# A change to a kernel

A Trainium2 kernel in raw Bass. Each change is traced through the code before it is run; then its result is given, and at the end why.

## The inputs

From the reference program:

~~~python
kernel_name = 'mk_adaln_d1_jaxref_r8_cbb38b'
_drawn_inputs = setup_inputs
def setup_inputs(seed: int=0):
    np.random.seed(seed)
    _w = jnp.asarray
    def _L0_attn_setup():
        import jax, jax.numpy as jnp
        import numpy as np
        import math
        D = 128
        H = 16
        HEAD_D = D // H
        T = 256
        B = 4
        key = jax.random.key(seed)
        k1, k2, k3 = jax.random.split(key, 3)
        x = jax.random.normal(k1, (B, T, D), dtype=jnp.float32)
        w_attn = jax.random.normal(k2, (D, D + 2 * HEAD_D), dtype=jnp.float32) * (1.0 / math.sqrt(D))
        w_proj = jax.random.normal(k3, (D, D), dtype=jnp.float32) * (1.0 / math.sqrt(D))
        return {'x': x, 'w_attn': w_attn, 'w_proj': w_proj}
    _L0_attn_in = _L0_attn_setup()
    def _L0_ffn_setup():
        import jax, jax.numpy as jnp
        import numpy as np
        B, S, D, H, E, K = (2, 128, 128, 64, 16, 4)
        HS = 2 * H
        def silu(z):
            return z * jax.nn.sigmoid(z)
        key = jax.random.key(seed)
        ks = jax.random.split(key, 8)
        sc = lambda fan_in: 1.0 / np.sqrt(fan_in)
        x = jax.random.normal(ks[0], (B, S, D), jnp.float32)
        gate_w = jax.random.normal(ks[1], (E, D), jnp.float32) * sc(D)
        ws_in = jax.random.normal(ks[2], (D, HS), jnp.float32) * sc(D)
        vs_in = jax.random.normal(ks[3], (D, HS), jnp.float32) * sc(D)
        ws_out = jax.random.normal(ks[4], (HS, D), jnp.float32) * sc(HS)
        e_win = jax.random.normal(ks[5], (E, D, H), jnp.float32) * sc(D)
        e_vin = jax.random.normal(ks[6], (E, D, H), jnp.float32) * sc(D)
        e_wout = jax.random.normal(ks[7], (E, H, D), jnp.float32) * sc(H)
        return {'x': x, 'gate_w': gate_w, 'ws_in': ws_in, 'vs_in': vs_in, 'ws_out': ws_out, 'e_win': e_win, 'e_vin': e_vin, 'e_wout': e_wout}
    _L0_ffn_in = _L0_ffn_setup()
    _L0_c = _w((lambda *s: np.random.randn(*s).astype(np.float32) * 0.05)(2, 128))
    _L0_wmod = _w((lambda *s: np.random.randn(*s).astype(np.float32) * 0.05)(128, 6 * 128) * 128 ** (-0.5))
    _d = {'L0_attn_x': _L0_attn_in['x'], 'L0_attn_w_attn': _L0_attn_in['w_attn'], 'L0_attn_w_proj': _L0_attn_in['w_proj'], 'L0_ffn_gate_w': _L0_ffn_in['gate_w'], 'L0_ffn_ws_in': _L0_ffn_in['ws_in'], 'L0_ffn_vs_in': _L0_ffn_in['vs_in'], 'L0_ffn_ws_out': _L0_ffn_in['ws_out'], 'L0_ffn_e_win': _L0_ffn_in['e_win'], 'L0_ffn_e_vin': _L0_ffn_in['e_vin'], 'L0_ffn_e_wout': _L0_ffn_in['e_wout'], 'L0_c': _L0_c, 'L0_wmod': _L0_wmod}
    _x0 = _d['L0_attn_x']
    _d['L0_attn_x'] = jax.random.normal(jax.random.fold_in(jax.random.key(seed), 1), (2, 1024, 128), dtype=_x0.dtype)
    del _x0
    return _d
def setup_inputs(seed=0):
    import zlib
    import numpy as np
    out = dict(_drawn_inputs(seed))
    spreads = {}
    factors = {}
    for name, (base, spread) in spreads.items():
        noise = np.random.default_rng([zlib.crc32(name.encode()), seed]).standard_normal(out[name].shape)
        drawn = base * np.exp(spread * noise) if base else spread * noise
        out[name] = jnp.asarray(drawn.astype(out[name].dtype))
    for name, factor in factors.items():
        out[name] = (out[name] * factor).astype(out[name].dtype)
    return out
~~~

## The kernel

This version passes the check below. Parts that the changes do not touch are left out, as marked.

~~~python
import concourse.bass as bass
from concourse import mybir
from contextlib import ExitStack
def adaln_attention_moe_kernel(nc, x_d, w_attn_d, w_proj_d, gate_d, ws_in_d, vs_in_d, ws_out_d,
                               e_win_d, e_vin_d, e_wout_d, c_d, wmod_d, out_d):
    f32, bf16, f32r = mybir.dt.float32, mybir.dt.bfloat16, mybir.dt.float32r
    ALU, ACT, AX = mybir.AluOpType, mybir.ActivationFunctionType, mybir.AxisListType
    B, T, D = x_d.shape
    P = 128
    HD = (w_attn_d.shape[1] - D) // 2
    H = D // HD
    E, _, F = e_win_d.shape
    TOPK = 4
    TB = T // P
    NU = B * TB
    CH = 4 * P
    NC = B * T // CH
    CB = T // CH
    G = 4
    HG = H // G
    GORDER = (0, 2, 1, 3)
    SCALE = float(HD) ** -0.5
    EPS = 1e-5
    LOW = -3.0e38
    NS, NM, NPB = 3, 3, 3
    FC = E * F // P
    EC = P // F
    Q = 64
    HH = H // 2
    NPAIR = HH // 2
    PRODUCTS = ((0, 2), (0, 1), (1, 1), (0, 0), (1, 0), (2, 0))
    KROWS = len(PRODUCTS) * HD
    MROWS, SROWS = 2 * KROWS, 2 * KROWS + 4
    LO_ROWS, MID_ROWS = HD, 3 * HD
    CHUNKS = [c for half in range(CB) for c in range(half, NC, CB)]
    LAST = CHUNKS[-1]
    order = [u for c in CHUNKS for u in (range(4 * c + 3, 4 * c - 1, -1) if c == LAST else range(4 * c, 4 * c + 4))]
    place = {u: p for p, u in enumerate(order)}
    turn_of = {c: i for i, c in enumerate(CHUNKS)}
    jobs = []
    for u in order:
# ... lines 42 to 54 left out
    STEP = 0.87
    MAX_LEAD, MAX_RATE = 9.0, 0.74
    SPACE = {"shift": 1.3, "oT": 1.7, "yT": 1.2, "proj": 1.4, "h2": 1.6, "route": 1.3, "combT": 1.3, "turn": 1.5,
             "hT": 1.6, "q0": 2.6, "q1": 2.6, "k": 2.6, "v": 1.2, "gated": 0.0}
    RANK = ("shift", "proj", "yT", "oT", "hT", "q0", "q1", "k", "v", "h2", "route", "combT", "turn", "down")
# ... lines 60 to 107 left out
    def emit(x):
        plan.append(x)
        then(x)
    def maxes():
        while vins and vins[0][0] <= st["now"]:
            emit(vins.pop(0)[1])
        while st["job"] < len(jobs) and st["spent"] <= st["now"] * MAX_RATE + MAX_LEAD:
            one_max()
    def one_max():
        j = st["job"]
        st["job"] += 1
        st["spent"] += 0.07 + 0.565 * jobs[j][5] * jobs[j][7] / CH
        plan.append(("max", j))
        if j == last_job[jobs[j][0]]:
            emit(("split_max", jobs[j][0]))
# ... lines 123 to 146 left out
    def step(cost):
        st["now"] += cost
        maxes()
        others()
    c0, c1 = CHUNKS[0], CHUNKS[1]
# ... lines 152 to 157 left out
    def through_shift(u):
        while st["job"] <= last_job[u]:
            one_max()
        while ("shift", u) not in plan:
            x = next(x for x in smalls if x[1] == ("shift", u))
            smalls.remove(x)
            emit(x[1])
# ... lines 165 to 206 left out
    at, use, uses = {}, {}, [0] * 4
# ... lines 208 to 218 left out
    q_no = {x[1]: n for n, x in enumerate(x for x in plan if x[0] == "q0")}
# ... lines 220 to 223 left out
    with ctx:
        def sb(name, shape, dt):
            return ctx.enter_context(nc.sbuf_tensor(name, shape, dt))
        def sem(name):
            return ctx.enter_context(nc.semaphore(name))
        xs = sb("xs", [P, NU, D], f32)
        xn = sb("xn", [P, 2, 4, D], f32)
        hT = sb("hT", [P, NC, CH], f32)
        w_attn = sb("w_attn", [P, D + 2 * HD], f32)
# ... lines 233 to 245 left out
        wk = sb("wk", [P, P], f32)
        rowno, colno = sb("rowno", [P, 1], f32), sb("colno", [P, Q, 2], f32)
        has_mid, has_lo, is_one = sb("has_mid", [P, 1], f32), sb("has_lo", [P, 1], f32), sb("is_one", [P, 1], f32)
        k_hi_part = sb("k_hi_part", [P, CH], bf16)
        k_rest = sb("k_rest", [P, CH], f32)
        k_mid_part = sb("k_mid_part", [P, CH], bf16)
# ... lines 252 to 258 left out
        mv = sb("mv", [P, NU, 2], f32)
        neg_half = sb("neg_half", [P, 4], f32)
        rstd = sb("rstd", [P, NU], f32)
        qp = [sb(f"qp{i}", [Q, 2, CH, 2], bf16) for i in range(3)]
        q_left = sb("q_left", [Q, CH, 2], f32)
        qa = sb("qa", [P, B, NPAIR, 2 * T], bf16)
        k_all = sb("k_all", [P, CH], bf16)
        ka = sb("ka", [P, 2, B, T], bf16)
        in_group = sb("in_group", [P, 4], f32)
        va = sb("va", [P, NU, 32], f32)
        mn = sb("mn", [P, 2, 2, 2, 2, NPAIR], f32)
        shift = sb("shift", [P, 2, 4, 2, NPAIR], bf16)
        shiftT = sb("shiftT", [32, 2, P], bf16)
        pr = sb("pr", [P, NPB, G, CH], f32)
        osb = sb("osb", [P, 2, CH], f32)
        rec = sb("rec", [P, 2, H], f32)
        y = sb("y", [P, 2, D], f32)
        yT = sb("yT", [P, 2, P], f32)
        ident = sb("ident", [P, P], f32)
        identb = sb("identb", [P, P], bf16)
        onehot = sb("onehot", [P, Q, 2], bf16)
        tri = sb("tri", [P, Q], bf16)
        SENT = E + TOPK
        eg = sb("eg", [P, NU, SENT], f32)
        rest = sb("rest", [P, 4, SENT], f32)
        top = sb("top", [P, 4, 8], f32)
        tsum = sb("tsum", [P, 2, 4], f32)
        fT = sb("fT", [P, CH], f32)
        res = sb("res", [P, 2, 4, D], f32)
        comb_d = nc.dram_tensor("comb_rows", [NC, E, CH], f32, kind="Internal").ap()
        bank = [ctx.enter_context(nc.psum_tensor(f"bank{i}", [P, CH], f32)) for i in range(8)]
        s_bank, m_bank, o_bank = bank[0:NS], bank[NS:NS + NM], bank[6]
        small = [bank[7], o_bank, bank[1], bank[2]]
        x_in = [sem(f"x_in{c}") for c in range(NC)]
        w_attn_in, w_proj_in, c_in, wmod_in, gate_in = (sem("w_attn_in"), sem("w_proj_in"), sem("c_in"), sem("wmod_in"),
                                                        sem("gate_in"))
        q_in = [sem(f"q_in{c}") for c in range(NC)]
        shift_in = [sem(f"shift_in{u}") for u in range(NU)]
        consts, wk_ready, rows_ready, cleared = sem("consts"), sem("wk_ready"), sem("rows_ready"), sem("cleared")
        tri_ready, picker_ready = sem("tri_ready"), sem("picker_ready")
        dve, pool = sem("dve"), sem("pool")
        stats_ready, rstd_ready, xn_ready = sem("stats_ready"), sem("rstd_ready"), sem("xn_ready")
        c_exp, csil_ready, gs_ready, projg_ready = sem("c_exp"), sem("csil_ready"), sem("gs_ready"), sem("projg_ready")
        small_ready = [sem(f"small_ready{i}") for i in range(4)]
        small_read = [sem(f"small_read{i}") for i in range(4)]
        q_hi, k_hi, q_parts, k_mid, k_left, k_done = (
            sem("q_hi"), sem("k_hi"), sem("q_parts"), sem("k_mid"), sem("k_left"),
            sem("k_done"))
        s_ready, s_read, m_ready, m_read = sem("s_ready"), sem("s_read"), sem("m_ready"), sem("m_read")
        max_split, masked = sem("max_split"), sem("masked")
        pv_done, evac_done = sem("pv_done"), sem("evac_done")
        x1_stats, share_ready, sent_ready = sem("x1_stats"), sem("share_ready"), sem("sent_ready")
        w_in, up_split, h2_parts = sem("w_in"), sem("up_split"), sem("h2_parts")
# ... lines 312 to 314 left out
        out_sent = [sem(f"out_sent{c}") for c in range(NC)]
        block = ctx.enter_context(nc.Block())
        @block.sync
        def _(sp):
            xv = x_d.rearrange("b (t p) d -> p (b t) d", p=P)
            sp.dma_start(xs[:, 4 * c0:4 * c0 + 4, :], xv[:, 4 * c0:4 * c0 + 4, :]).then_inc(x_in[c0], 16)
            sp.dma_start(w_attn[:, :], w_attn_d).then_inc(w_attn_in, 16)
            for c in CHUNKS[1:]:
                sp.dma_start(xs[:, 4 * c:4 * c + 4, :], xv[:, 4 * c:4 * c + 4, :]).then_inc(x_in[c], 16)
            sp.dma_start(gate_w[:, :], gate_d).then_inc(gate_in, 16)
            sp.dma_start(w_proj[:, :], w_proj_d).then_inc(w_proj_in, 16)
            for x in plan:
                kind = x[0]
                if kind == "q_rest" and x[2]:
                    c = x[1]
                    b, t0 = c // CB, c % CB * CH
                    sp.wait_ge(q_hi, 2 * q_no[c] + 2)
                    for i in range(3):
                        if i == 1:
                            sp.wait_ge(q_parts, q_no[c] + 1)
                        for n in range(len(PRODUCTS)):
                            if PRODUCTS[n][0] == i:
                                for hf in range(2):
                                    r = KROWS * hf + n * HD
                                    sp.dma_start(qa[r:r + HD, b, :, 2 * t0:2 * t0 + 2 * CH],
                                                 qp[i][32 * hf:32 * hf + 32, q_no[c] % 2, :, :]).then_inc(q_in[c], 16)
                elif kind == "fetch":
                    for i, w_d in enumerate((e_win_d, e_vin_d)):
                        sp.dma_start(sl[:, 2 * i:2 * i + 2, :].rearrange("p s (e f) -> p (s e) f", f=F),
                                     w_d.rearrange("e d f -> d e f")).then_inc(w_in, 16)
                    sp.dma_start(w_out[:, 1:, :], e_wout_d.rearrange("(c s) f d -> (s f) c d", s=EC)).then_inc(w_in, 16)
                    sp.dma_start(sl[:, 4, 0:P], ws_in_d).then_inc(w_in, 16)
                    sp.dma_start(sl[:, 4, P:2 * P], vs_in_d).then_inc(w_in, 16)
                    sp.dma_start(w_out[:, 0, :], ws_out_d).then_inc(w_in, 16)
                elif kind == "shift":
                    u = x[1]
                    b, t = u // TB, u % TB
                    sp.wait_ge(small_read[at[x]], use[x] + 1)
                    for hf in range(2):
                        for a in range(2):
                            r, s = MROWS + 2 * hf, 8 * (2 * hf + a)
                            q0 = 2 * (t * P + Q * a)
                            sp.dma_start(qa[r:r + 2, b, :, q0:q0 + 2 * Q],
                                         shiftT[s:s + 8, place[u] % 2, :]).then_inc(shift_in[u], 16)
                elif kind == "combT" and x[1] != LAST:
                    c = x[1]
                    sp.wait_ge(small_read[at[x]], use[x] + 1)
                    sp.dma_start(comb_d[c], combT[:, turn_of[c] % 2, :]).then_inc(comb_out[c], 16)
                elif kind == "spread":
                    c = x[1]
                    sp.wait_ge(comb_out[c], 16)
                    if turn_of[c]:
                        sp.wait_ge(gated_up, FC * turn_of[c])
                    rows = comb_d[c].rearrange("(f s) t -> s f t", s=EC)
                    for s in range(EC):
                        sp.dma_start(comb_wide[F * s:F * s + F, :, :],
                                     rows[s].unsqueeze(0).broadcast_to([F, FC, CH])).then_inc(comb_in[c], 16)
                elif kind == "turn":
                    c = x[1]
                    ov = out_d.rearrange("b (t p) d -> p (b t) d", p=P)
                    sp.wait_ge(small_read[at[x]], use[x] + 1)
                    sp.dma_start(ov[:, 4 * c:4 * c + 4, :], res[:, turn_of[c] % 2, :, :]).then_inc(out_sent[c], 16)
            for c in range(NC):
                sp.wait_ge(out_sent[c], 16)
        @block.gpsimd
        def _(gp):
            steps = [0]
            def own(ins):
                steps[0] += 1
                ins.then_inc(pool, 1)
                gp.wait_ge(pool, steps[0])
            def split(hi, lo, whole, done):
                own(gp.tensor_copy(hi, whole))
                gp.tensor_tensor(lo, whole, hi, ALU.subtract).then_inc(done, 1)
            gp.iota(rowno[:, :], pattern=[[0, 1]], base=0, channel_multiplier=1,
                    allow_small_or_imprecise_dtypes=True).then_inc(rows_ready, 1)
            gp.memset(wk[:, :], 0.0).then_inc(cleared, 1)
            gp.memset(neg_half[:, :], -0.5).then_inc(pool, 1)
            steps[0] += 1
            own(gp.memset(ident[:, :], 0.0))
            gp.affine_select(out=ident[:, :], in_=ident[:, :], compare_op=ALU.not_equal, fill=1.0, base=0,
                             pattern=[[-1, P]], channel_multiplier=1).then_inc(consts, 1)
            for x in plan:
                kind = x[0]
                if kind in ("norm", "norm2"):
# ... lines 400 to 403 left out
                    else:
                        gp.wait_ge(x1_stats, 4 * turn_of[c] + 4)
                    own(gp.tensor_scalar(rstd[:, us], mv[:, us, 1], EPS, None, ALU.add))
                    gp.tensor_tensor(rstd[:, us], rstd[:, us], neg_half[:, :], ALU.pow).then_inc(rstd_ready, 1)
                    k = norm_no[x]
                    if x not in (("norm", c0), ("norm2", LAST)):
# ... lines 410 to 413 left out
                        for i in range(4):
                            u = 4 * c + i
                            ins = gp.tensor_scalar(xn[:, k % 2, i, :], xs[:, u, :], mv[:, u, 0:1], rstd[:, u:u + 1],
                                                   ALU.subtract, ALU.mult)
                        ins.then_inc(xn_ready, 1)
                    if x == ("norm", c0):
                        gp.iota(colno[:, :, :], pattern=[[1, Q], [0, 2]], base=0, channel_multiplier=0,
                                allow_small_or_imprecise_dtypes=True).then_inc(rows_ready, 1)
                        own(gp.memset(va[:, :, :], 0.0))
                        gp.memset(va[:, :, HD:HD + 1], 1.0).then_inc(cleared, 1)
                        gp.wait_ge(consts, 1)
                        gp.tensor_copy(identb[:, :], ident[:, :]).then_inc(consts, 1)
                        own(gp.tensor_scalar(in_group[:, 2:3], rowno[:, :], float(MROWS), None, ALU.is_ge))
                        own(gp.tensor_scalar(in_group[:, 3:4], rowno[:, :], float(MROWS + 2), None, ALU.is_lt))
                        own(gp.tensor_tensor(in_group[:, 2:3], in_group[:, 2:3], in_group[:, 3:4], ALU.mult))
                        own(gp.tensor_scalar(in_group[:, 3:4], rowno[:, :], float(KROWS), None, ALU.is_lt))
                        own(gp.tensor_tensor(in_group[:, 0:1], in_group[:, 2:3], in_group[:, 3:4], ALU.add))
                        gp.tensor_scalar(in_group[:, 1:2], in_group[:, 0:1], -1.0, 1.0, ALU.mult, ALU.add
                                         ).then_inc(rows_ready, 1)
                elif kind == "cond":
                    gp.wait_ge(small_read[at[x]], use[x] + 1)
                    own(gp.tensor_scalar(mod[:, 4, :], mod[:, 4, :], 1.0, None, ALU.add))
                    own(gp.tensor_scalar(gs[:, 1, :], mod[:, 5, :], 0.0, 2.0, ALU.is_ge, ALU.mult))
                    own(gp.tensor_scalar(gs[:, 1, :], gs[:, 1, :], -1.0, None, ALU.add))
                    own(gp.tensor_tensor(gs[:, 0, :], mod[:, 5, :], gs[:, 1, :], ALU.mult))
                    own(gp.tensor_scalar(gs[:, 0, :], gs[:, 0, :], 0.25, None, ALU.max))
                    gp.tensor_tensor(gs[:, 0, :], gs[:, 0, :], gs[:, 1, :], ALU.mult).then_inc(gs_ready, 1)
                elif kind == "gates":
                    gp.wait_ge(small_read[at[x]], use[x] + 1)
                    own(gp.tensor_scalar(gw[:, 1, :, :], gw[:, 0, :, :], 0.0, 2.0, ALU.is_ge, ALU.mult))
                    own(gp.tensor_scalar(gw[:, 1, :, :], gw[:, 1, :, :], -1.0, None, ALU.add))
                    own(gp.tensor_tensor(gw[:, 0, :, :], gw[:, 0, :, :], gw[:, 1, :, :], ALU.mult))
# ... lines 446 to 448 left out
                    gp.tensor_tensor(w_projg[:, :, :], gw[:, 0, :, :], w_proj[:, :].unsqueeze(1).broadcast_to([P, B, D]),
                                     ALU.mult).then_inc(projg_ready, 1)
                elif kind == "q_rest" and x[1] != c0 and x[2]:
                    c = x[1]
                    k = q_no[c]
                    gp.wait_ge(small_read[at["q0", c]], use["q0", c] + 1)
                    gp.wait_ge(small_read[at["q1", c]], use["q1", c] + 1)
                    own(gp.tensor_copy(qp[1][:, k % 2, :, :], q_left[:, :, :]))
                    gp.tensor_tensor(qp[2][:, k % 2, :, :], q_left[:, :, :], qp[1][:, k % 2, :, :], ALU.subtract
                                     ).then_inc(q_parts, 1)
                elif kind == "k_mid" and x[1] != c0:
                    c = x[1]
                    gp.wait_ge(k_mid, q_no[c] + 1)
                    gp.wait_ge(k_done, q_no[c])
                    gp.tensor_tensor(k_all[:, :], k_rest[:, :], k_mid_part[:, :], ALU.subtract).then_inc(k_left, 1)
                elif kind == "picker":
                    gp.memset(eg[:, :, E:SENT], -1.0).then_inc(pool, 1)
                    steps[0] += 1
                    own(gp.memset(picker[:, :, :], 0.0))
                    for i in range(1, TOPK):
                        ins = gp.memset(eg[:, :, E + i:E + i + 1], -1.0 - i)
# ... lines 470 to 481 left out
                elif kind == "h2_split":
# ... lines 483 to 485 left out
                    if turn_of[c] >= 2:
                        gp.wait_ge(m_ready, in_m["vin", CHUNKS[turn_of[c] - 2], FC] + 1)
                    split(hT_parts[:, k, 0, :], hT_parts[:, k, 1, :], hT[:, c, :], h2_parts)
                elif kind == "gate":
                    c, f = x[1:]
                    gp.wait_ge(comb_in[c], 32)
                    gp.wait_ge(s_read, in_s["hin", c, f] + 1)
                    gp.tensor_tensor(sl[:, f, :], sl[:, f, :], comb_wide[:, f - 1, :], ALU.mult).then_inc(gated_up, 1)
                elif kind == "scores":
                    n, g = x[1:]
# ... lines 496 to 503 left out
        def _(act):
            act.dma_start(cT[:, :], c_d.rearrange("b d -> d b"), allow_slow_non_contiguous=True).then_inc(c_in, 16)
            act.dma_start(wmod[:, :, :], wmod_d.rearrange("k (j d) -> k j d", j=6)).then_inc(wmod_in, 16)
            for x in plan:
# ... lines 508 to 522 left out
                elif kind in ("q0", "q1"):
# ... lines 524 to 526 left out
                    if k >= 2:
                        act.wait_ge(q_in[CHUNKS[k - 2]], 12 * 16)
                    act.activation(qp[0][:, k % 2, :, int(kind[1])], small[at[x]][0:Q, :], ACT.Copy).then_inc(q_hi, 1)
                elif kind == "k":
                    c = x[1]
                    k = q_no[c]
                    act.wait_ge(small_ready[at[x]], use[x] + 1)
                    act.wait_ge(rows_ready, 4)
                    if k:
                        act.wait_ge(small_read[at["k", CHUNKS[k - 1]]], use["k", CHUNKS[k - 1]] + 1)
                    act.activation(k_hi_part[:, :], small[at[x]][:, :], ACT.Copy, scale=has_mid[:, :]).then_inc(k_hi, 1)
                elif kind == "k_mid":
                    c = x[1]
                    k = q_no[c]
                    act.wait_ge(small_read[at["k", c]], use["k", c] + 1)
                    if k:
                        act.wait_ge(k_left, k)
                    act.activation(k_mid_part[:, :], k_rest[:, :], ACT.Copy, scale=has_lo[:, :]).then_inc(k_mid, 1)
                elif kind == "shift":
                    u = x[1]
# ... lines 547 to 582 left out
                elif kind == "combT":
                    c = x[1]
                    act.wait_ge(small_ready[at[x]], use[x] + 1)
                    if turn_of[c] >= 2:
                        act.wait_ge(comb_out[CHUNKS[turn_of[c] - 2]], 16)
                    act.activation(combT[:, turn_of[c] % 2, :], small[at[x]][0:E, :], ACT.Copy).then_inc(small_read[at[x]], 1)
                elif kind == "gated":
                    c = x[1]
                    d = ("down", c)
                    act.wait_ge(small_ready[at[d]], use[d] + 1)
                    act.activation(fT[:, :], small[at[d]][:, :], ACT.Copy, scale=gs[:, 0, c // CB:c // CB + 1]
                                   ).then_inc(small_read[at[d]], 1)
        @block.vector
        def _(v):
            steps = [0]
            def own(ins):
                steps[0] += 1
                ins.then_inc(dve, 1)
                v.wait_ge(dve, steps[0])
            for x in plan:
                kind = x[0]
                if kind == "stats":
                    c = x[1]
                    v.wait_ge(x_in[c], 16)
                    for u in range(4 * c, 4 * c + 4):
                        steps[0] += 1
                        v.bn_stats(stat6[:, u, :], xs[:, u, :]).then_inc(dve, 1)
                    v.wait_ge(dve, steps[0])
                    for u in range(4 * c, 4 * c + 4):
# ... lines 612 to 624 left out
                elif kind == "silu":
# ... lines 626 to 628 left out
                    own(v.tensor_tensor(csil[:, 3, :], cT[:, :], csil[:, 2, :], ALU.mult))
                    v.tensor_copy(csil_wide[:, :, :], csil[:, 3, :].unsqueeze(2).broadcast_to([P, B, P])
                                  ).then_inc(csil_ready, 1)
                elif kind == "cond":
                    v.wait_ge(w_attn_in, 16)
                    for s in range(2):
                        for hf in range(2):
                            ins = v.tensor_copy(
                                wq[:, Q * s + 32 * hf:Q * s + 32 * hf + 32].rearrange("p (d r) -> p d r", r=NPAIR),
                                w_attn[:, 64 * hf:64 * hf + 64].rearrange("p (r s d) -> p s d r", s=2, d=HD)[:, s])
                    ins.then_inc(wk_ready, 1)
                    v.wait_ge(cleared, 1)
                    v.tensor_copy(wk[:, 0:MROWS].rearrange("p (x d) -> p x d", d=HD),
                                  w_attn[:, D:D + HD].unsqueeze(1).broadcast_to([P, MROWS // HD, HD])
                                  ).then_inc(wk_ready, 1)
                    v.wait_ge(small_ready[at[x]], use[x] + 1)
                    own(v.tensor_copy(mod[:, :, :], small[at[x]][:, 0:6 * B].rearrange("p (j b) -> p j b", b=B)))
                    v.tensor_scalar(mod[:, 1, :], mod[:, 1, :], 1.0, None, ALU.add).then_inc(small_read[at[x]], 1)
                    v.wait_ge(rows_ready, 2)
                    v.tensor_scalar(onehot[:, :, :], colno[:, :, :], rowno[:, 0:1], None, ALU.is_equal)
                    v.tensor_scalar(tri[:, :], colno[:, :, 0], rowno[:, 0:1], LOW, ALU.is_gt, ALU.mult).then_inc(tri_ready, 1)
                    v.wait_ge(rows_ready, 3)
                    v.wait_ge(tri_ready, 1)
                    own(v.tensor_scalar(has_mid[:, :], rowno[:, :], float(KROWS), -float(KROWS), ALU.is_ge, ALU.mult))
                    own(v.tensor_tensor(rowno[:, :], rowno[:, :], has_mid[:, :], ALU.add))
                    v.tensor_scalar(has_mid[:, :], rowno[:, :], float(MID_ROWS), None, ALU.is_lt)
                    v.tensor_scalar(has_lo[:, :], rowno[:, :], float(LO_ROWS), None, ALU.is_lt)
                    v.tensor_scalar(is_one[:, :], rowno[:, :], float(KROWS), None, ALU.is_ge).then_inc(rows_ready, 1)
                elif kind == "gates":
                    v.wait_ge(small_ready[at[x]], use[x] + 1)
                    v.tensor_copy(gateT[:, :], small[at[x]][:, B * D:B * D + E])
                    v.tensor_copy(gw[:, 0, :, :], small[at[x]][:, 0:B * D].rearrange("p (b d) -> p b d", b=B)
                                  ).then_inc(small_read[at[x]], 1)
                elif kind == "q_rest":
# ... lines 663 to 670 left out
                    if c == c0 and s:
                        v.wait_ge(small_read[at["q0", c]], use["q0", c] + 1)
                        v.wait_ge(small_read[at[q]], use[q] + 1)
                        own(v.tensor_copy(qp[1][:, k % 2, :, :], q_left[:, :, :]))
                        v.tensor_tensor(qp[2][:, k % 2, :, :], q_left[:, :, :], qp[1][:, k % 2, :, :], ALU.subtract
                                        ).then_inc(q_parts, 1)
                elif kind == "k_rest":
                    c = x[1]
                    k = q_no[c]
                    v.wait_ge(k_hi, k + 1)
                    if k:
                        v.wait_ge(k_left, k)
                    v.scalar_tensor_tensor(k_rest[:, :], small[at["k", c]][:, :], is_one[:, :], k_hi_part[:, :],
                                           ALU.add, ALU.subtract).then_inc(small_read[at["k", c]], 1)
                elif kind == "k_mid" and x[1] == c0:
                    v.wait_ge(k_mid, 1)
                    v.tensor_tensor(k_all[:, :], k_rest[:, :], k_mid_part[:, :], ALU.subtract).then_inc(k_left, 1)
                elif kind == "k_set":
                    c = x[1]
                    b, t0 = c // CB, c % CB * CH
                    v.wait_ge(k_left, q_no[c] + 1)
                    for hf in range(2):
                        ins = v.tensor_scalar(ka[:, hf, b, t0:t0 + CH], k_all[:, :], in_group[:, hf:hf + 1], None, ALU.mult)
                    ins.then_inc(k_done, 1)
                elif kind == "v":
                    c = x[1]
                    v.wait_ge(small_ready[at[x]], use[x] + 1)
                    v.wait_ge(cleared, 2)
                    v.tensor_copy(va[:, 4 * c:4 * c + 4, 0:HD], small[at[x]][:, 0:4 * HD].rearrange("p (t d) -> p t d", d=HD)
                                  ).then_inc(small_read[at[x]], 1)
                elif kind == "max":
                    u, a, part, hf, r, n, k0, w, m = jobs[x[1]]
                    k = in_m[x]
                    v.wait_ge(m_ready, k + 1)
                    if x[1] and jobs[x[1] - 1][0] != u and place[u] >= 2:
                        v.wait_ge(max_split, place[u] - 1)
                    v.tensor_reduce(mn[:, place[u] % 2, part, hf, a, r:r + n],
                                    m_bank[k % NM][:, 0:n * w].rearrange("p (n w) -> p n w", w=w), AX.X, ALU.max, negate=True
                                    ).then_inc(m_read, 1)
                elif kind == "split_max":
# ... lines 711 to 719 left out
                    own(v.tensor_copy(shift[:, s, :, 0, :], whole))
                    v.tensor_tensor(shift[:, s, :, 1, :], whole, shift[:, s, :, 0, :], ALU.subtract).then_inc(max_split, 1)
                elif kind == "oT":
                    u = x[1]
# ... lines 724 to 731 left out
                    v.tensor_tensor(y[:, p, :].rearrange("p (g h d) -> p h g d", h=HG, g=G), o[:, :, :, 0:HD],
                                    r.unsqueeze(3).broadcast_to([P, HG, G, HD]), ALU.mult).then_inc(small_read[at[x]], 1)
                elif kind == "proj":
                    u = x[1]
                    v.wait_ge(small_ready[at[x]], use[x] + 1)
                    v.tensor_tensor(xs[:, u, :], xs[:, u, :], small[at[x]][:, 0:D], ALU.add).then_inc(small_read[at[x]], 1)
                    v.wait_ge(small_read[at[x]], use[x] + 1)
                    own(v.bn_stats(stat6[:, u, :], xs[:, u, :]))
                    v.bn_aggr(mv[:, u, :], stat6[:, u, :]).then_inc(x1_stats, 1)
                elif kind == "pick":
# ... lines 742 to 760 left out
                    v.tensor_tensor(eg[:, us, 0:E], rest[:, :, 0:E], tsum[:, 1, :].unsqueeze(2).broadcast_to([P, 4, E]),
                                    ALU.mult).then_inc(share_ready, 1)
                elif kind == "comb":
                    c, f = x[1:]
                    k = in_m[x]
                    v.wait_ge(s_read, in_s["hin", c, f] + 1)
                    v.wait_ge(m_ready, k + 1)
                    v.tensor_tensor(sl[:, f, :], sl[:, f, :], m_bank[k % NM][:, :], ALU.mult).then_inc(m_read, 1)
                elif kind == "vin":
                    c, f = x[1:]
# ... lines 771 to 775 left out
                    else:
                        v.wait_ge(gated_up, gate_no["gate", c, f] + 1)
                    v.wait_ge(m_ready, k + 1)
                    v.tensor_tensor(sl[:, f, :], sl[:, f, :], m_bank[k % NM][:, :], ALU.mult).then_inc(m_read, 1)
                elif kind == "turn":
                    c = x[1]
                    p = turn_of[c]
                    v.wait_ge(small_ready[at[x]], use[x] + 1)
                    if p >= 2:
                        v.wait_ge(out_sent[CHUNKS[p - 2]], 16)
                    v.tensor_tensor(res[:, p % 2, :, :], small[at[x]][:, :].rearrange("p (t d) -> p t d", d=D),
                                    xs[:, 4 * c:4 * c + 4, :], ALU.add).then_inc(small_read[at[x]], 1)
        @block.tensor
        def _(pe):
            def mm(out, lhsT, rhs, start=True, stop=True):
                return pe.matmul(out, lhsT, rhs, start=start, stop=stop, skip_group_check=True)
            def small_free(x):
                if use[x]:
                    pe.wait_ge(small_read[at[x]], use[x])
            PARTS = ((0, 0), (1, 0), (0, 1))
            pe.wait_ge(consts, 1)
            for x in plan:
# ... lines 798 to 820 left out
                elif kind in ("q0", "q1"):
# ... lines 822 to 824 left out
                    pe.wait_ge(wk_ready, 1)
                    mm(small[at[x]][0:Q, :], wq[:, Q * s:Q * s + Q], hT[:, c, :]).then_inc(small_ready[at[x]], 1)
                elif kind == "k":
                    c = x[1]
                    pe.wait_ge(wk_ready, 2)
                    small_free(x)
                    mm(small[at[x]][:, :], wk[:, :], hT[:, c, :]).then_inc(small_ready[at[x]], 1)
                elif kind == "v":
                    c = x[1]
# ... lines 834 to 837 left out
                elif kind == "max":
# ... lines 839 to 841 left out
                    if x[1] == 0:
                        pe.wait_ge(tri_ready, 1)
                    if x[1] == 0 or jobs[x[1] - 1][0] // 4 != u // 4:
                        pe.wait_ge(q_in[u // 4], 12 * 16)
                        pe.wait_ge(k_done, q_no[u // 4] + 1)
                    if k >= NM:
                        pe.wait_ge(m_read, k - NM + 1)
                    to = m_bank[k % NM][:, 0:n * w].rearrange("p (n w) -> p n w", w=w)
                    q0 = t * P + Q * a
                    for i in range(n):
                        ins = mm(to[:, i, :], qa[0:MROWS, b, r + i, 2 * q0:2 * q0 + 2 * Q],
                                 ka[0:MROWS, hf, b, k0:k0 + w], stop=not m)
                    if m:
                        ins = mm(to[:, :, w - Q:w], onehot[:, :, :].rearrange("p q s -> p (q s)"),
                                 tri[:, :].unsqueeze(1).broadcast_to([P, n, Q]), start=False)
                    ins.then_inc(m_ready, 1)
                elif kind == "shift":
                    u = x[1]
                    pe.wait_ge(max_split, split_no[u] + 1)
                    pe.wait_ge(consts, 2)
                    small_free(x)
# ... lines 863 to 881 left out
                elif kind == "hin":
                    c, f = x[1:]
                    k = in_s[x]
                    pe.wait_ge(up_split, 3)
                    pe.wait_ge(h2_parts, turn_of[c] + 1)
                    pe.wait_ge(s_read, k - NS + 1)
                    for n, (i, j) in enumerate(PARTS):
# ... lines 889 to 899 left out
                elif kind == "comb":
# ... lines 901 to 904 left out
                    pe.wait_ge(m_read, k - NM + 1)
                    mm(m_bank[k % NM][:, :], picker[:, f - 1, :], combT[:, turn_of[c] % 2, :]).then_inc(m_ready, 1)
                elif kind == "down":
                    c, f = x[1:]
# ... lines 909 to 944 left out
                elif kind == "proj":
# ... lines 946 to 948 left out
                    small_free(x)
                    mm(small[at[x]][:, 0:D], yT[:, place[u] % 2, :], w_projg[:, u // TB, :]).then_inc(small_ready[at[x]], 1)
                elif kind == "route":
                    c = x[1]
# ... lines 953 to 958 left out
                elif kind == "combT":
                    c = x[1]
                    pe.wait_ge(share_ready, turn_of[c] + 1)
                    small_free(x)
                    for i in range(4):
# ... lines 964 to 972 left out
_INS = ["L0_attn_x", "L0_attn_w_attn", "L0_attn_w_proj", "L0_ffn_gate_w", "L0_ffn_ws_in", "L0_ffn_vs_in",
        "L0_ffn_ws_out", "L0_ffn_e_win", "L0_ffn_e_vin", "L0_ffn_e_wout", "L0_c", "L0_wmod"]
def kernel(**inputs):
# ... lines 976 to 981 left out
    for name in _INS:
        a = _np.ascontiguousarray(inputs[name])
        arrays[f"in_{name}"] = a
        args.append(nc.dram_tensor(f"in_{name}", a.shape, _mybir.dt.from_np(a.dtype), kind="ExternalInput").ap())
    x = inputs["L0_attn_x"]
    args.append(nc.dram_tensor("out_x", x.shape, _mybir.dt.float32, kind="ExternalOutput").ap())
# ... lines 988 to 991 left out
~~~

## The check

Each version is built for the chip and then run in the instruction-level simulator with its race detector on. The run must end, and the outputs must be finite and agree with the reference within bounds. A version can fail by a data race, a semaphore race, a deadlock, NaN or inf, wrong values, a read of memory that it has not written, or a refusal by the build. The simulator fills memory that was never written with NaN and refuses most reads of bytes that still belong to an earlier tile. The race detector takes semaphore waits and drains, with what follows from them, as order. Queue order serves between TensorE's matmuls and transposes, except in the row-tile case below; on another engine it does not order a compute instruction's write after an earlier compute instruction's read, whatever the distance. It also counts as data races, when nothing orders them, two engines on one PSUM bank and 32-partition quadrant, reads included; two matmuls from different row tiles of one tiling mode into one bank and quadrant; and two Pool instructions in which different Q7 cores both read or both write the same 16 partitions, the cores being counted from each operand's start partition. A wait on an engine's compute instruction covers its earlier compute instructions. Most reads of SBUF or PSUM bytes last written under another tensor's name are refused, padding included.

## Change 1, to the kernel above

~~~diff
--- before.py
+++ after.py
@@ -30,7 +30,7 @@
     NPAIR = HH // 2
     PRODUCTS = ((0, 2), (0, 1), (1, 1), (0, 0), (1, 0), (2, 0))
     KROWS = len(PRODUCTS) * HD
-    MROWS, SROWS = 2 * KROWS, 2 * KROWS + 4
+    SROWS = Q + KROWS + 2
     LO_ROWS, MID_ROWS = HD, 3 * HD
     CHUNKS = [c for half in range(CB) for c in range(half, NC, CB)]
     LAST = CHUNKS[-1]
@@ -262,7 +262,7 @@
         qp = [sb(f"qp{i}", [Q, 2, CH, 2], bf16) for i in range(3)]
         q_left = sb("q_left", [Q, CH, 2], f32)
         qa = sb("qa", [P, B, NPAIR, 2 * T], bf16)
-        k_all = sb("k_all", [P, CH], bf16)
+        k_all = sb("k_all", [P, B, T], bf16)
         ka = sb("ka", [P, 2, B, T], bf16)
         in_group = sb("in_group", [P, 4], f32)
         va = sb("va", [P, NU, 32], f32)
@@ -284,7 +284,6 @@
         top = sb("top", [P, 4, 8], f32)
         tsum = sb("tsum", [P, 2, 4], f32)
         fT = sb("fT", [P, CH], f32)
-        res = sb("res", [P, 2, 4, D], f32)
         comb_d = nc.dram_tensor("comb_rows", [NC, E, CH], f32, kind="Internal").ap()
         bank = [ctx.enter_context(nc.psum_tensor(f"bank{i}", [P, CH], f32)) for i in range(8)]
         s_bank, m_bank, o_bank = bank[0:NS], bank[NS:NS + NM], bank[6]
@@ -295,6 +294,7 @@
         q_in = [sem(f"q_in{c}") for c in range(NC)]
         shift_in = [sem(f"shift_in{u}") for u in range(NU)]
         consts, wk_ready, rows_ready, cleared = sem("consts"), sem("wk_ready"), sem("rows_ready"), sem("cleared")
+        qa_cleared = sem("qa_cleared")
         tri_ready, picker_ready = sem("tri_ready"), sem("picker_ready")
         dve, pool = sem("dve"), sem("pool")
         stats_ready, rstd_ready, xn_ready = sem("stats_ready"), sem("rstd_ready"), sem("xn_ready")
@@ -329,13 +329,14 @@
                     c = x[1]
                     b, t0 = c // CB, c % CB * CH
                     sp.wait_ge(q_hi, 2 * q_no[c] + 2)
+                    sp.wait_ge(qa_cleared, 1)
                     for i in range(3):
                         if i == 1:
                             sp.wait_ge(q_parts, q_no[c] + 1)
                         for n in range(len(PRODUCTS)):
                             if PRODUCTS[n][0] == i:
                                 for hf in range(2):
-                                    r = KROWS * hf + n * HD
+                                    r = Q * hf + n * HD
                                     sp.dma_start(qa[r:r + HD, b, :, 2 * t0:2 * t0 + 2 * CH],
                                                  qp[i][32 * hf:32 * hf + 32, q_no[c] % 2, :, :]).then_inc(q_in[c], 16)
                 elif kind == "fetch":
@@ -352,7 +353,7 @@
                     sp.wait_ge(small_read[at[x]], use[x] + 1)
                     for hf in range(2):
                         for a in range(2):
-                            r, s = MROWS + 2 * hf, 8 * (2 * hf + a)
+                            r, s = Q * hf + KROWS, 8 * (2 * hf + a)
                             q0 = 2 * (t * P + Q * a)
                             sp.dma_start(qa[r:r + 2, b, :, q0:q0 + 2 * Q],
                                          shiftT[s:s + 8, place[u] % 2, :]).then_inc(shift_in[u], 16)
@@ -373,7 +374,7 @@
                     c = x[1]
                     ov = out_d.rearrange("b (t p) d -> p (b t) d", p=P)
                     sp.wait_ge(small_read[at[x]], use[x] + 1)
-                    sp.dma_start(ov[:, 4 * c:4 * c + 4, :], res[:, turn_of[c] % 2, :, :]).then_inc(out_sent[c], 16)
+                    sp.dma_start(ov[:, 4 * c:4 * c + 4, :], xs[:, 4 * c:4 * c + 4, :]).then_inc(out_sent[c], 16)
             for c in range(NC):
                 sp.wait_ge(out_sent[c], 16)
         @block.gpsimd
@@ -423,13 +424,8 @@
                         gp.memset(va[:, :, HD:HD + 1], 1.0).then_inc(cleared, 1)
                         gp.wait_ge(consts, 1)
                         gp.tensor_copy(identb[:, :], ident[:, :]).then_inc(consts, 1)
-                        own(gp.tensor_scalar(in_group[:, 2:3], rowno[:, :], float(MROWS), None, ALU.is_ge))
-                        own(gp.tensor_scalar(in_group[:, 3:4], rowno[:, :], float(MROWS + 2), None, ALU.is_lt))
-                        own(gp.tensor_tensor(in_group[:, 2:3], in_group[:, 2:3], in_group[:, 3:4], ALU.mult))
-                        own(gp.tensor_scalar(in_group[:, 3:4], rowno[:, :], float(KROWS), None, ALU.is_lt))
-                        own(gp.tensor_tensor(in_group[:, 0:1], in_group[:, 2:3], in_group[:, 3:4], ALU.add))
-                        gp.tensor_scalar(in_group[:, 1:2], in_group[:, 0:1], -1.0, 1.0, ALU.mult, ALU.add
-                                         ).then_inc(rows_ready, 1)
+                        gp.tensor_scalar(in_group[:, 0:1], rowno[:, :], float(KROWS + 2), None, ALU.is_lt)
+                        gp.tensor_scalar(in_group[:, 1:2], rowno[:, :], float(Q), None, ALU.is_ge).then_inc(rows_ready, 1)
                 elif kind == "cond":
                     gp.wait_ge(small_read[at[x]], use[x] + 1)
                     own(gp.tensor_scalar(mod[:, 4, :], mod[:, 4, :], 1.0, None, ALU.add))
@@ -459,8 +455,8 @@
                 elif kind == "k_mid" and x[1] != c0:
                     c = x[1]
                     gp.wait_ge(k_mid, q_no[c] + 1)
-                    gp.wait_ge(k_done, q_no[c])
-                    gp.tensor_tensor(k_all[:, :], k_rest[:, :], k_mid_part[:, :], ALU.subtract).then_inc(k_left, 1)
+                    b, t0 = c // CB, c % CB * CH
+                    gp.tensor_tensor(k_all[:, b, t0:t0 + CH], k_rest[:, :], k_mid_part[:, :], ALU.subtract).then_inc(k_left, 1)
                 elif kind == "picker":
                     gp.memset(eg[:, :, E:SENT], -1.0).then_inc(pool, 1)
                     steps[0] += 1
@@ -599,6 +595,7 @@
                 steps[0] += 1
                 ins.then_inc(dve, 1)
                 v.wait_ge(dve, steps[0])
+            v.memset(qa[32:64, :, :, :], 0.0).then_inc(qa_cleared, 1)
             for x in plan:
                 kind = x[0]
                 if kind == "stats":
@@ -638,19 +635,17 @@
                                 w_attn[:, 64 * hf:64 * hf + 64].rearrange("p (r s d) -> p s d r", s=2, d=HD)[:, s])
                     ins.then_inc(wk_ready, 1)
                     v.wait_ge(cleared, 1)
-                    v.tensor_copy(wk[:, 0:MROWS].rearrange("p (x d) -> p x d", d=HD),
-                                  w_attn[:, D:D + HD].unsqueeze(1).broadcast_to([P, MROWS // HD, HD])
+                    v.tensor_copy(wk[:, :].rearrange("p (f x d) -> p f x d", f=2, d=HD)[:, :, 0:len(PRODUCTS), :],
+                                  w_attn[:, D:D + HD].unsqueeze(1).unsqueeze(1).broadcast_to([P, 2, len(PRODUCTS), HD])
                                   ).then_inc(wk_ready, 1)
                     v.wait_ge(small_ready[at[x]], use[x] + 1)
                     own(v.tensor_copy(mod[:, :, :], small[at[x]][:, 0:6 * B].rearrange("p (j b) -> p j b", b=B)))
                     v.tensor_scalar(mod[:, 1, :], mod[:, 1, :], 1.0, None, ALU.add).then_inc(small_read[at[x]], 1)
-                    v.wait_ge(rows_ready, 2)
+                    v.wait_ge(rows_ready, 3)
+                    own(v.tensor_scalar(has_mid[:, :], rowno[:, :], float(Q), -float(Q), ALU.is_ge, ALU.mult))
+                    own(v.tensor_tensor(rowno[:, :], rowno[:, :], has_mid[:, :], ALU.add))
                     v.tensor_scalar(onehot[:, :, :], colno[:, :, :], rowno[:, 0:1], None, ALU.is_equal)
                     v.tensor_scalar(tri[:, :], colno[:, :, 0], rowno[:, 0:1], LOW, ALU.is_gt, ALU.mult).then_inc(tri_ready, 1)
-                    v.wait_ge(rows_ready, 3)
-                    v.wait_ge(tri_ready, 1)
-                    own(v.tensor_scalar(has_mid[:, :], rowno[:, :], float(KROWS), -float(KROWS), ALU.is_ge, ALU.mult))
-                    own(v.tensor_tensor(rowno[:, :], rowno[:, :], has_mid[:, :], ALU.add))
                     v.tensor_scalar(has_mid[:, :], rowno[:, :], float(MID_ROWS), None, ALU.is_lt)
                     v.tensor_scalar(has_lo[:, :], rowno[:, :], float(LO_ROWS), None, ALU.is_lt)
                     v.tensor_scalar(is_one[:, :], rowno[:, :], float(KROWS), None, ALU.is_ge).then_inc(rows_ready, 1)
@@ -684,13 +679,14 @@
                                            ALU.add, ALU.subtract).then_inc(small_read[at["k", c]], 1)
                 elif kind == "k_mid" and x[1] == c0:
                     v.wait_ge(k_mid, 1)
-                    v.tensor_tensor(k_all[:, :], k_rest[:, :], k_mid_part[:, :], ALU.subtract).then_inc(k_left, 1)
+                    b, t0 = c0 // CB, c0 % CB * CH
+                    v.tensor_tensor(k_all[:, b, t0:t0 + CH], k_rest[:, :], k_mid_part[:, :], ALU.subtract).then_inc(k_left, 1)
                 elif kind == "k_set":
                     c = x[1]
                     b, t0 = c // CB, c % CB * CH
                     v.wait_ge(k_left, q_no[c] + 1)
                     for hf in range(2):
-                        ins = v.tensor_scalar(ka[:, hf, b, t0:t0 + CH], k_all[:, :], in_group[:, hf:hf + 1], None, ALU.mult)
+                        ins = v.tensor_scalar(ka[:, hf, b, t0:t0 + CH], k_all[:, b, t0:t0 + CH], in_group[:, hf:hf + 1], None, ALU.mult)
                     ins.then_inc(k_done, 1)
                 elif kind == "v":
                     c = x[1]
@@ -779,11 +775,8 @@
                     v.tensor_tensor(sl[:, f, :], sl[:, f, :], m_bank[k % NM][:, :], ALU.mult).then_inc(m_read, 1)
                 elif kind == "turn":
                     c = x[1]
-                    p = turn_of[c]
                     v.wait_ge(small_ready[at[x]], use[x] + 1)
-                    if p >= 2:
-                        v.wait_ge(out_sent[CHUNKS[p - 2]], 16)
-                    v.tensor_tensor(res[:, p % 2, :, :], small[at[x]][:, :].rearrange("p (t d) -> p t d", d=D),
+                    v.tensor_tensor(xs[:, 4 * c:4 * c + 4, :], small[at[x]][:, :].rearrange("p (t d) -> p t d", d=D),
                                     xs[:, 4 * c:4 * c + 4, :], ALU.add).then_inc(small_read[at[x]], 1)
         @block.tensor
         def _(pe):
@@ -849,11 +842,11 @@
                     to = m_bank[k % NM][:, 0:n * w].rearrange("p (n w) -> p n w", w=w)
                     q0 = t * P + Q * a
                     for i in range(n):
-                        ins = mm(to[:, i, :], qa[0:MROWS, b, r + i, 2 * q0:2 * q0 + 2 * Q],
-                                 ka[0:MROWS, hf, b, k0:k0 + w], stop=not m)
+                        ins = mm(to[:, i, :], qa[Q * hf:Q * hf + KROWS, b, r + i, 2 * q0:2 * q0 + 2 * Q],
+                                 k_all[Q * hf:Q * hf + KROWS, b, k0:k0 + w], stop=not m)
                     if m:
-                        ins = mm(to[:, :, w - Q:w], onehot[:, :, :].rearrange("p q s -> p (q s)"),
-                                 tri[:, :].unsqueeze(1).broadcast_to([P, n, Q]), start=False)
+                        ins = mm(to[:, :, w - Q:w], onehot[Q * hf:Q * hf + Q, :, :].rearrange("p q s -> p (q s)"),
+                                 tri[Q * hf:Q * hf + Q, :].unsqueeze(1).broadcast_to([Q, n, Q]), start=False)
                     ins.then_inc(m_ready, 1)
                 elif kind == "shift":
                     u = x[1]
~~~

### Trace

1. Hunks in order.
- a. `MROWS` removed; `SROWS` goes from 100 to 64+48+2 = 114.
- b. `k_all` grows to [P, B, T] bf16; `res` removed; new semaphore `qa_cleared`.
- c. SP: waits `qa_cleared`; q rows move to `Q*hf + n*HD` (0-47, 64-111); shift rows move to 48-49 and 112-113; the output DMA reads `xs`.
- d. Pool: `in_group` becomes two compares; `k_mid` writes a chunk slice of `k_all` and drops `wait_ge(k_done, ...)`.
- e. DVE: new `memset(qa[32:64])`; `wk` copy in two groups of 48 columns; `rowno` folded by 64 before `onehot` and `tri`; the waits `rows_ready, 2` and `tri_ready, 1` go; `k_all` slices; `turn` adds into `xs` in place.
- f. PE `max`: operands become partitions `Q*hf .. Q*hf+48` of `qa` and `k_all`; the mask matmul uses 64 partitions from `Q*hf`. Output stays `m_bank[k % 3]`, banks 3-5.

2. Constants. D=128, HD=8, H=16, KROWS=48, Q=64, NPAIR=4, CH=512, NC=4, CB=2, CHUNKS=[0,2,1,3]. `MROWS` has no printed use left. The scores matmul that presumably reads `SROWS` is left out, as are the `jobs` list and `then`/`others`; their lines are not guessed at.

3. Space. `k_all` goes from 1024 to 4096 bytes (+3072); `res` frees 2·4·128·4 = 4096. Net -1024 bytes per partition.

4. Who writes `qa` rows 0-113? Rows 0-47 and 64-111: q DMAs, 6 products × 2 halves = 12, matching `12 * 16`. Rows 48-49 and 112-113: shift DMAs. Rows 50-63: only the memset. The memset covers partitions 32-63, one aligned quadrant of SBUF, all columns. It overlaps q rows 32-47; `sp.wait_ge(qa_cleared, 1)` precedes those DMAs. Shift DMAs into 48-49 come later on SP: a shift needs `max_split`, which needs `m_ready`, which needs `q_in`, so they are issued after that wait. PE sees the memset through `q_in`. Every row up to 113 is written and ordered.

5. `qa_cleared` has one increment and waits for 1 only; nothing is ambiguous. The memset is first on DVE, waits on nothing and does not touch `steps[0]`. Its neighbour `bn_stats` touches other tensors.

6. `wk`. The view `p (f x d)` with f=2, d=8 gives x=8; `0:6` fills columns 0-47 and 64-111; the rest stay zero from the Pool memset, ordered by `v.wait_ge(cleared, 1)`. Source shape [P,2,6,8] matches. K rows land on 0-47 and 64-111, facing the q rows.

7. `rowno` and Pool. Pool increments `rows_ready` three times: `rowno` iota, `colno` iota, last `in_group` instruction. Between the first iota and the new reads of `rowno` stand `own(gp.memset(ident...))` and other own waits, which cover it. The two `in_group` writes hit columns 0 and 1, partitions from 0, same cores. The first has no increment, but a wait on the second covers it. DVE overwrites `rowno` only after `v.wait_ge(rows_ready, 3)`; value 4 comes from DVE itself later. Closed by that wait.

8. Does dropping `v.wait_ge(tri_ready, 1)` matter? It ordered the write of `rowno` after the reads by `onehot` and `tri`. The write now comes first, under `own`. `has_mid` is read by `own(v.tensor_tensor(rowno, rowno, has_mid))` and rewritten after that wait. Both hazards are covered by the second `own`.

9. Values. `rowno` = p mod 64. `has_mid`: rows <24; `has_lo`: rows <8; `is_one`: rows 48-63 and 112-127. So `k_all` is 1 on 48-63, where `wk` is zero. `in_group[:,0]` keeps p<50, `in_group[:,1]` keeps p≥64. For hf=0, `ka` holds K on 0-47 and ones on 48-49. For hf=1 it holds K on 64-111, ones from 112; rows to 113 are in range. Rows 50-63 are 0×0. `onehot[64:128]` and `tri[64:128]` repeat rows 0-63, which the new slices need. Before, rows 64-127 of `onehot` were zero, so the mask sum is unchanged.

10. Dropped `gp.wait_ge(k_done, q_no[c])`. It guarded reuse of one buffer. Slices now: c=0 → b0, 0:512; c=2 → b1, 0:512; c=1 → b0, 512:1024; c=3 → b1, 512:1024. Each is written once. `k_set` reads after `k_left`. PE reads `k_all` after `pe.wait_ge(k_done, q_no+1)`, which follows from `k_left`; `k_done` is incremented by DVE alone, so earlier chunks are covered. `k_rest` and `k_mid_part` reuse stays under the `k_left` waits.

11. `turn` in place. Output and second input are the same pattern. Earlier readers of `xs[c]` include `norm2` (on Pool, except for `LAST`) and DVE `bn_stats` in `proj`. `small_ready` for `turn` follows the FFN of chunk c, which hangs on `h2_parts`, `hT`, `xn_ready`; the middle of that chain is left out. The `bn_stats` is under `own`. The DMA waits `small_read`. Nothing printed writes `xs[c]` after. No fault shown.

12. New PE operands. `lhsT` = `qa[0:48]` or `qa[64:112]`, 128 columns; `rhs` starts on the same partition. The Trainium skill, "TensorE: Matmul & The Clock Gate", states that the row tile follows the operands' start partition, at 0/32/64/96; 0 and 64 are legal. Score and mask matmuls of one job both start at `Q*hf`, with K=48 and K=64, so one row position per job and one bank per job.

13. Do the two row tiles meet in a bank? Before, every max matmul started at partition 0. Now hf=0 jobs run at row 0 and hf=1 jobs at row 64, each writing all 128 partitions of `m_bank[k % 3]`. The Trainium skill, "PSUM — Partial Sum Buffer", states that different row tiles must not access one bank together, and the check withdraws queue order across them. Run: k=0,1,2 use banks 3,4,5, distinct. k=3 reuses bank 3 after `pe.wait_ge(m_read, 1)`. That increment is on the reduce of job 0, which waited `m_ready ≥ 1`, set on the last matmul of job 0 and covering its earlier ones. A middle k waits `m_read ≥ k-2`, the reduce of use k-3, same bank. The last job does likewise. `comb` carries the same wait. The semaphore chain orders every reuse, whichever hf.

14. Do neighbours in other banks rely on queue order? Max jobs read `qa` rows 0-47 or 64-111 while shift DMAs write 48-49 and 112-113: disjoint. Max writes only banks 3-5, which `small` (7, 6, 1, 2) and `s_bank` (0-2) do not share. Within a job, the mask matmul with `start=False` follows same-row matmuls; its flags are untouched by the diff. `ins.then_inc(m_ready, 1)` is seen by DVE only for its own bank.

15. Weighing. No printed line gives an unwritten read, an ambiguous wait, a cycle or a changed sum. The riskiest new access is the row-64 matmul into a bank last written from row 0, closed by `pe.wait_ge(m_read, k - NM + 1)`. Remaining doubt lies in the unprinted scores lines and in the detector's handling of row tiles. The forecast is a pass, with a data race as the next likeliest result.

Verdict before the run: it passes the check (chance of passing: 66 in 100).

### Result

The version passed the check. It also gave the right result on a Trainium2 chip.

## Why change 1 passed

A near version failed with a data race:

~~~text
RaceCondition: Serialization hazard (Pool instruction with Q7 core 2 writing SBUF partitions 32-47 then Pool instruction with Q7 core 0 writing SBUF partitions 32-47): the earlier instruction is Pool instruction #8 and engine Pool is only synchronized with Pool instructions through #4 when the current instruction issues; two Q7 cores both reading, or both writing, the same 16 SBUF partitions at the same time can corrupt data and hang the Pool engine (seen on trn2 hardware). Make the Pool engine wait for the earlier instruction's completion before it issues the current one.
Earlier instruction:
[cut]
~~~

From that version to this one:

~~~diff
--- before.py
+++ after.py
@@ -295,4 +295,5 @@
         shift_in = [sem(f"shift_in{u}") for u in range(NU)]
         consts, wk_ready, rows_ready, cleared = sem("consts"), sem("wk_ready"), sem("rows_ready"), sem("cleared")
+        qa_cleared = sem("qa_cleared")
         tri_ready, picker_ready = sem("tri_ready"), sem("picker_ready")
         dve, pool = sem("dve"), sem("pool")
@@ -329,5 +330,5 @@
                     b, t0 = c // CB, c % CB * CH
                     sp.wait_ge(q_hi, 2 * q_no[c] + 2)
-                    sp.wait_ge(cleared, 2)
+                    sp.wait_ge(qa_cleared, 1)
                     for i in range(3):
                         if i == 1:
@@ -391,5 +392,4 @@
             gp.memset(wk[:, :], 0.0).then_inc(cleared, 1)
             gp.memset(neg_half[:, :], -0.5).then_inc(pool, 1)
-            gp.memset(qa[32:64, :, :, :], 0.0).then_inc(cleared, 1)
             steps[0] += 1
             own(gp.memset(ident[:, :], 0.0))
@@ -596,4 +596,5 @@
                 ins.then_inc(dve, 1)
                 v.wait_ge(dve, steps[0])
+            v.memset(qa[32:64, :, :, :], 0.0).then_inc(qa_cleared, 1)
             for x in plan:
                 kind = x[0]
@@ -691,5 +692,5 @@
                     c = x[1]
                     v.wait_ge(small_ready[at[x]], use[x] + 1)
-                    v.wait_ge(cleared, 3)
+                    v.wait_ge(cleared, 2)
                     v.tensor_copy(va[:, 4 * c:4 * c + 4, 0:HD], small[at[x]][:, 0:4 * HD].rearrange("p (t d) -> p t d", d=HD)
                                   ).then_inc(small_read[at[x]], 1)
~~~

The fragile place is the new clearing of `qa[32:64]`. Rows 50-63 of `qa` have no other printed writer, and `SROWS` now reaches 114.

The near version did this on Pool: `gp.memset(qa[32:64, :, :, :], 0.0)` directly after `gp.memset(neg_half[:, :], -0.5)`, with no wait between them. The deciding rule comes from the check and the message: Q7 cores are counted from each operand's start partition, and two unsynchronized Pool instructions may not have different cores writing the same 16 partitions. An operand starting at 0 gives partitions 32-47 to core 2, and one starting at 32 gives them to core 0. The later instruction of the message, with core 0 on partitions 32-47, is the `qa` memset, the only printed Pool write that starts at partition 32. The earlier one is a preceding full-height write such as the `neg_half` memset; the cut message does not show which. The neighbouring Pool writes also stand unwaited in the passing kernel, but they all start at partition 0, so each core keeps its partitions.

The near version on a chip: not run.

The passing version uses `v.memset(qa[32:64, :, :, :], 0.0).then_inc(qa_cleared, 1)` on VectorE, outside that rule. `sp.wait_ge(qa_cleared, 1)` orders the q DMAs into rows 32-47 after it.

The trace in hindsight. The forecast was right. Steps 4, 5 and 13 decided it: the `qa_cleared` wait orders the memset before the q DMAs, and `pe.wait_ge(m_read, k - NM + 1)` orders bank reuse across row tiles. Step 5 checked the memset's neighbours on VectorE but did not note that the choice of engine avoided the Pool core hazard.

Steps 2, 4, 11 and 13 rested partly on left-out lines: the scores matmul and its waits, the chain from `norm2` to `turn`, and the TensorE side of `vin`. The pass settles the doubts of step 15 for the check, and the chip run gave the right result.

To carry over. When a change adds a Pool write whose operand starts at a partition other than 0, count the Q7 cores from that start partition, as the check does, and look for a wait on the neighbouring Pool instructions that write the same 16 partitions. When the write sits on another engine, check the semaphore that orders later writers of those rows.
